# A change to a kernel

A Trainium2 kernel in raw Bass. Each change is traced through the code before it is run; then its result is given, and at the end why.

## The kernel

This version passes the check below. Parts that the changes do not touch are left out, as marked.

~~~python
from contextlib import ExitStack
import concourse.bass as bass
from concourse import mybir
P = 128
F32 = mybir.dt.float32
F32R = mybir.dt.float32r
I32 = mybir.dt.int32
U16 = mybir.dt.uint16
BF16 = mybir.dt.bfloat16
ALU = mybir.AluOpType
ACT = mybir.ActivationFunctionType
AX = mybir.AxisListType
ds = bass.ds
FAR = 1.0e30
EPS = 1.0e-5
# ... lines 16 to 21 stand in the diff
        self.const = sem("pre_const")
        self.zeros = sem("pre_zeros")
        self.rows = sem("pre_rows")
        self.rows2 = sem("pre_rows2")
        self.floats = sem("pre_floats")
        self.turned = sem("pre_turned")
        self.extremes = sem("pre_extremes")
        self.extremes_turned = sem("pre_extremes_turned")
        self.best = sem("pre_best")
        self.row = sem("pre_row")
# ... lines 32 to 40 stand in the diff
        self.chain = sem("pre_chain")
class AdjSems:
    def __init__(self, sem):
        self.self_hot = sem("adj_self_hot")
        self.hot = sem("adj_hot")
        self.mm = sem("adj_mm")
        self.evac = sem("adj_evac")
        self.turned = sem("adj_turned")
        self.copied = sem("adj_copied")
# ... lines 50 to 54 left out
        self.dinv = sem("adj_dinv")
# ... lines 56 to 59 left out
        self.root = sem("ln0_root")
        self.norm = sem("ln0_norm")
        self.act = sem("ln0_act")
        self.chain = sem("ln0_chain")
# ... lines 64 to 73 stand in the diff
        self.mm = sem("rel_mm")
        self.ybuf = sem("rel_ybuf")
        self.yout = sem("rel_yout")
# ... lines 77 to 83 stand in the diff
        self.low = sem("sum_low")
        self.mm = sem("sum_mm")
        self.yhigh = sem("sum_yhigh")
        self.ylow = sem("sum_ylow")
        self.ymm = sem("sum_ymm")
        self.ofree = sem("sum_ofree")
# ... lines 90 to 94 left out
        self.turned = sem(f"{name}_turned")
# ... lines 96 to 103 left out
class Transform:
    def __init__(self, sems, first, tiles):
        self.copied, self.turned, self.high, self.low, self.mm, self.ohigh, self.ofree = sems
        self.first, self.last = first, first + tiles
class Aggregation:
# ... lines 109 to 115 stand in the diff
            self.norm, self.act = sem(f"{name}_norm"), sem(f"{name}_act")
        if residual and normed:
            self.stat, self.root = sem(f"{name}_stat"), sem(f"{name}_root")
# ... lines 119 to 122 left out
def gnn_stack(nc, A, out):
    x, src, dst, rel = A["x"], A["src"], A["dst"], A["edge_type_34"]
    N, D = x.shape
    E = src.shape[0]
    NR = A["L1_gnn_W_rel"].shape[0]
    KB = D // P
    KG = KB // 2
    HF = D // 2
    NT = -(-N // P)
    NP = NT * P
    EC = -(-E // P)
    ECP = -(-(EC + QUAD - 1) // QUAD) * QUAD
# ... lines 135 to 145 stand in the diff
    messages = nc.dram_tensor("messages", (YROWS, D), F32).ap()
    inv_table = nc.dram_tensor("inv_table", (NP * NR, 1), F32).ap()
    with ExitStack() as ctx:
        def sb(name, shape, dt):
            return ctx.enter_context(nc.sbuf_tensor(name, shape, dt))
        def sem(name):
            return ctx.enter_context(nc.semaphore(name))
        adj = sb("adj", [P, NT, NP], U16)
        h_act = sb("h_act", [P, NT, D], F32)
        xw = sb("xw", [P, 2, NT, D], F32R)
        w_a = sb("w_a", [P, 2, KB, D], F32R)
        w_raw = sb("w_raw", [P, KB, D], F32)
        agg_w = sb("agg_w", [P, 2, NT, P], F32R)[:]
        h_t = sb("h_t", [P, 2, KB, P], F32R)
        rows = sb("rows", [P, 4, D], F32)
        bias = rows[:, 3, :]
        iota_n = sb("iota_n", [P, NP], U16)
        ident = sb("ident", [P, P], F32)
        ones = sb("ones", [P, P], F32)
        ident_bf = sb("ident_bf", [P, P], BF16)
        ones_r = sb("ones_r", [P, 2], F32R)
        consts = sb("consts", [P, 3], F32)
# ... lines 168 to 179 stand in the diff
        ctl_col = sb("ctl_col", [1, NT], I32)
        ctl_low = sb("ctl_low", [1, 1], I32)
        deg = sb("deg", [P, NT], F32)
        dinv = sb("dinv", [P, NT], F32)
        att = sb("att", [P, 2, NT], F32)
        att_two = sb("att_two", [P, 2, 1], F32)
        seg_max = sb("seg_max", [P, 2, NT], F32)
        stats = sb("stats", [P, 2, 6], F32)
# ... lines 188 to 200 stand in the diff
        raw_flat = w_raw[:].rearrange("p k d -> p (k d)")
        n_eq = NR * ECP
        run_count = h_flat[:, 0:n_eq]
        eq_rel = raw_flat[:, 0:n_eq // 2].bitcast(BF16)
        eq_tile = h_flat[:, 0:NT * ECP].rearrange("p (t j) -> p t j", t=NT)
        eq_work = h_flat[:, NT * ECP:2 * NT * ECP].rearrange("p (t j) -> p t j", t=NT)
# ... lines 207 to 217 left out
            return xtile if n in ("L2a", "L2b") else rows[:, u, :]
# ... lines 219 to 231 left out
        work_f = h_flat[:, work0 + ECP:work0 + 2 * ECP]
        col_no = h_flat[:, work0 + 2 * ECP:work0 + 3 * ECP]
        before = h_flat[:, work0 + 3 * ECP:work0 + 3 * ECP + P]
        ps = ctx.enter_context(nc.psum_tensor("ps", [P, 8, 512], F32))
# ... lines 236 to 239 left out
        def turn_group(g):
            return ps[:, turn_bank[g], 0:2 * P]
        def acc_out(u):
            return ps[:, 2 + 2 * u:4 + 2 * u, 0:HF]
        def halves(ap):
            return ap.rearrange("p (h n) -> p h n", h=2)
# ... lines 246 to 251 stand in the diff
        x_land = [sem(f"x_land{u}") for u in range(2)]
        x_copy, zeroed = sem("x_copy"), sem("zeroed")
        rec_slot = [sem(f"rec_slot{k}") for k in range(4)]
        rec_back = sem("rec_back")
        inv_store = sem("inv_store")
        turn_taken = sem("turn_taken")
        C = AdjSems(sem)
        LN = NormSems(sem)
        STAGES = ("L0a", "L0b", "L1", "L2a", "L2b", "L3")
        t_sems = [sem(f"t_{n}") for n in ("copied", "turned", "high", "low", "mm", "ohigh", "ofree")]
        g_sems = [sem(f"g_{n}") for n in ("high", "low", "mm", "ofree")]
        RESID = ("L0b", "L1", "L2b", "L3")
        T = {n: Transform(t_sems, i * NT, NT) for i, n in enumerate(STAGES)}
        G = {n: Aggregation(sem, "g" + n, g_sems, i * NT, NT, n in RESID, n != "L3", n in ("L2a", "L2b"))
             for i, n in enumerate(STAGES)}
        S = {n: ScoreSems(sem, "s" + n) for n in ("L2a", "L2b")}
        R = RelSems(sem)
        y_store = [sem(f"y_store{u}") for u in range(2)]
        Q = SumSems(sem)
        y_land = [sem(f"y_land{b}") for b in range(QUAD)]
        block = ctx.enter_context(nc.Block())
        BIAS = {"L0a": "L0_gnn_b1", "L0b": "L0_gnn_b2", "L1": "L1_gnn_b_gcn", "L2a": "L2_gnn_b1", "L2b": "L2_gnn_b2",
# ... lines 274 to 277 left out
        BH = NT // 2
# ... lines 279 to 290 left out
        def column(c0, q, q0, k, last=ECP - 1):
# ... lines 292 to 302 left out
        def _(sp):
# ... lines 304 to 314 left out
            at = E
            while at < ECP * P:
                n = min(ECP * P - at, 3 * 80)
# ... lines 318 to 324 stand in the diff
                  .then_inc(w_land[h], 16)
            def dense_weights(n, w):
# ... lines 327 to 335 stand in the diff
                    sp.wait_ge(T[n].turned, KG * T[n].last)
                    sp.dma_start(x_place(n, 0), x_state[0:P, :]).then_inc(x_land[0], 16)
                def one(t, u, more, _):
                    xtile = x_place(n, u)
                    if more or n in S:
# ... lines 341 to 365 left out
            sp.wait_ge(C.inv, NT)
            sp.dma_start(inv_table.rearrange("(t p r) a -> p t (r a)", p=P, r=NR), inv_cnt).then_inc(inv_store, 16)
            sp.wait_ge(x_copy, 16)
            sp.wait_ge(zeroed, 16 * 3)
            sp.wait_ge(C.turned, NT)
            for u in range(2):
                sp.dma_start(rows[:, 1 + u, :], x_state[u * P:(u + 1) * P, :]).then_inc(x_land[u], 16)
            with sp.Fori(1, NT // 2) as i:
                for u in range(2):
# ... lines 375 to 383 stand in the diff
            with sp.Fori(1, NR) as r:
                for h in range(2):
                    sp.wait_ge(w_low, r * 2 + (w_no["rel"] * 2 - 1 + h))
                    sp.dma_start(w_raw[:, 3 * h:3 * h + 3, :],
                                 w_rel[ds(r, 1), 3 * h * P:3 * (h + 1) * P, :].rearrange("a (k p) d -> p (a k) d", p=P))\
# ... lines 389 to 395 stand in the diff
                    for b in range(QUAD):
                        j = column(c0, q, q0, b)
                        sp.wait_ge(Q.ylow, q * QUAD + b + 1)
                        sp.dma_start(w_raw[:, b, :], messages[ds(j * P, P), :])\
                          .then_inc(y_land[b], 16)
# ... lines 401 to 407 stand in the diff
                sp.wait_ge(G[last].ofree, G[last].last + 2)
                if n == "L2a":
                    sp.wait_ge(G[last].norm, NT)
# ... lines 411 to 423 stand in the diff
        def _(pool):
            pool.memset(stage_b, -1).then_inc(pre.pads, 1)
            pool.memset(agg_f, 0.0).then_inc(pre.zeros, 1)
            pool.memset(ident[:], 0.0).then_inc(pre.const, 1)
            pool.memset(before[:], 1.0).then_inc(pre.const, 1)
            pool.memset(ones[:], 1.0).then_inc(pre.const, 1)
            pool.memset(ones_r[:].bitcast(F32), 1.0).then_inc(pre.const, 1)
            pool.memset(consts[:, 0:1], EPS).then_inc(pre.const, 1)
            pool.memset(consts[:, 1:2], FAR).then_inc(pre.const, 1)
            pool.iota(consts[:, 2:3], pattern=[[1, 1]], base=CH, channel_multiplier=RC,
                      allow_small_or_imprecise_dtypes=True).then_inc(pre.const, 1)
            pool.iota(iota_n[:], pattern=[[1, NP]], base=0, channel_multiplier=0,
                      allow_small_or_imprecise_dtypes=True).then_inc(pre.const, 1)
            pool.iota(node_of[:], pattern=[[P, NT]], base=0, channel_multiplier=1,
                      allow_small_or_imprecise_dtypes=True).then_inc(pre.const, 1)
            pool.iota(col_no, pattern=[[1, ECP]], base=0, channel_multiplier=0,
                      allow_small_or_imprecise_dtypes=True).then_inc(pre.const, 1)
            pool.iota(col_up, pattern=[[1, ECP]], base=1, channel_multiplier=0,
# ... lines 442 to 458 stand in the diff
                pool.wait_ge(rec_slot[k], 16 * turn)
                pool.sem_inc(turn_taken, 1)
                pool.tensor_copy(rec_stage[:, k, :], rec_out[:, ds(j, 1), :].rearrange("p a w -> p (a w)"))\
                    .then_inc(pre.rec_copy, 1)
                pool.wait_ge(pre.rec_copy, j + 1)
                pool.sem_inc(turn_taken, 1)
                pool.indirect_dma_start(out=records, out_offset=bass.IndirectOffsetOnAxis(rec_stage[:, k, 0:1], 0),
                                        in_=rec_stage[:, k, 1:3], in_offset=None).then_inc(rec_slot[k], 16)
            with pool.Fori(0, (EC - 1) // 4) as i:
                for k in range(4):
                    put(4 * i + k, k, i)
            for j in range((EC - 1) // 4 * 4, EC):
                put(j, j % 4, j // 4)
            for k in range(4):
# ... lines 473 to 520 stand in the diff
            def split_high(n, slot, after, count):
                act.wait_ge(after, count)
                for h in range(2):
                    act.wait_ge(w_land[h], n * 16 + 16)
                    act.activation(w_slot[slot][:, 0, 3 * h:3 * h + 3, :], w_raw[:, 3 * h:3 * h + 3, :], ACT.Copy)\
                       .then_inc(w_high, 1)
            def turn_high(s, t, busy):
                for g in range(KG):
                    act.wait_ge(s.turned, KG * t + (g + 1))
                    if busy:
                        act.wait_ge(s.mm, KG * t + (g + 1 - KG))
                    act.activation(h_t[:, 0, 2 * g:2 * g + 2, :], turn_group(g).rearrange("p (k n) -> p k n", k=2), ACT.Copy)\
                       .then_inc(s.high, 1)
            def transform(n):
                s = T[n]
                turn_high(s, s.first, False)
                def one(t, u, more, _):
# ... lines 538 to 542 left out
                    if n in S:
                        act.wait_ge(S[n].kept, t + 1)
                        act.wait_ge(S[n].best, 2 * t)
                        for k in range(2):
                            act.activation(pen[:, k, :], adj[:, ds(t, 1), k * (NP // 2):(k + 1) * (NP // 2)]
                                           .rearrange("p a n -> p (a n)"), ACT.Relu,
                                           bias=consts[:, 1:2], scale=-FAR).then_inc(S[n].pen, 1)
# ... lines 550 to 556 left out
            def agg_gcn(n):
                g = G[n]
                def high(t, busy):
# ... lines 560 to 571 left out
            def agg_gat(n, following):
                g, s = G[n], S[n]
                def weights(t, busy):
                    act.wait_ge(s.row, t + 1)
                    for k in range(2):
                        if busy:
                            act.wait_ge(g.low, 2 * t + (2 * g.first + k - 1))
                        for b in range(BH):
                            ins = act.activation(logit[k][:, b, :], score_row(t, 0), ACT.Identity,
                                                 bias=att_s[:, BH * k + b:BH * k + b + 1])
# ... lines 582 to 585 left out
                    for k in range(2):
                        act.wait_ge(s.mask, 2 * t + (k + 1))
                        if busy:
                            act.wait_ge(g.mm, 2 * t + (2 * g.first + k - 1))
                        act.activation(agg_w[:, 0, BH * k:BH * (k + 1), :], logit[k], ACT.Copy).then_inc(g.high, 1)
                act.wait_ge(s.turned, 1)
                weights(0, False)
                split_high(w_no[following], 0, T[n].mm, KG * T[n].last)
                def one(t, u, more, _):
                    if more:
                        weights(t + 1, True)
# ... lines 597 to 603 stand in the diff
                act.wait_ge(C.turned, t)
                act.activation(adj_t, ps_flat[:, 0:NP], ACT.Copy, accum_out=deg[:, ds(t, 1)]).then_inc(C.evac, 1)
                act.wait_ge(C.turned, t + 1)
                act.activation(adj[:, :, ds(t * P, P)], ps_flat[:, 3 * 512:3 * 512 + NP].rearrange("p (s d) -> p s d", d=P),
                               ACT.Copy).then_inc(C.copied, 1)
            act.wait_ge(C.evac, NT)
            act.activation(small[:, 7, 0:NT], deg[:], ACT.Sqrt).then_inc(C.root, 1)
            split_high(w_no["L0a"], 0, C.evac, NT)
            tile_pairs(act, lambda t, u, more, _: root_and_relu(LN, t, True))
            transform("L0a")
            split_high(w_no["L0b"], 0, T["L0a"].mm, KG * T["L0a"].last)
            agg_gcn("L0a")
            transform("L0b")
            split_high(w_no["rel"], 0, T["L0b"].mm, KG * T["L0b"].last)
# ... lines 618 to 635 stand in the diff
                    act.wait_ge(Q.mm, KG * t)
                    act.activation(h_t[:, 0, 2 * g:2 * g + 2, :], turn_group(g).rearrange("p (k n) -> p k n", k=2), ACT.Copy)\
                       .then_inc(Q.high, 1)
            def sum_tile(t, more):
                q0, q1, c0 = quads(act, t)
                with act.Fori(q0, q1) as q:
                    for k in range(QUAD):
                        act.wait_ge(y_land[k], q * 16 + 16)
                        act.wait_ge(Q.ymm, q * QUAD + (k + 1))
# ... lines 645 to 660 left out
            agg_gcn("L3")
        @block.vector
        def _(dve):
            done = [0]
            def link(ins):
                done[0] += 1
# ... lines 667 to 674 stand in the diff
            def turn_low(s, t):
                for g in range(KG):
                    dve.wait_ge(s.high, KG * t + (g + 1))
                    dve.tensor_tensor(h_t[:, 1, 2 * g:2 * g + 2, :], turn_group(g).rearrange("p (k n) -> p k n", k=2),
                                      h_t[:, 0, 2 * g:2 * g + 2, :].bitcast(F32), ALU.subtract).then_inc(s.low, 1)
            def transform(n):
                s = T[n]
                def copy(t, u):
                    dve.tensor_copy(rows[:, u, :], tile_rows(h_act, t)).then_inc(s.copied, 1)
# ... lines 684 to 689 left out
                def one(t, u, more, two):
# ... lines 691 to 696 left out
                    ins = dve.scalar_tensor_tensor(
                        halves(tile_rows(xw[:, 1], t)), acc_out(u), 1.0 if n in S else dinv[:, ds(t, 1)],
                        halves(tile_rows(xw[:, 0], t).bitcast(F32)), ALU.mult, ALU.subtract)
                    if n in S:
                        dve.wait_ge(S[n].kept, t + 1)
                        dve.sem_inc(turn_taken, 1)
                        for k in range(2):
                            ins = dve.tensor_tensor_reduce(halves(att_junk[k]), acc_out(u), halves(att_rows[k]),
                                                           1.0, 0.0, ALU.mult, ALU.add, att_two[:, k, :])
                    ins.then_inc(s.ofree, 1)
                    if n in S:
# ... lines 708 to 711 left out
                        for k in range(2):
                            at = slice(k * (NP // 2), (k + 1) * (NP // 2))
# ... lines 714 to 731 left out
            def finish(n, t, u):
# ... lines 733 to 739 left out
                ins = dve.scalar_tensor_tensor(halves(tile_rows(h_act, t)), acc_out(u), scale, halves(bias),
# ... lines 741 to 756 left out
            def agg_gcn(n):
                g = G[n]
                def low(t):
                    for k in range(2):
                        dve.wait_ge(g.high, 2 * t + (2 * g.first + k + 1))
                        b = slice(BH * k, BH * (k + 1))
                        dve.tensor_tensor(agg_w[:, 1, b, :], adj[:, b, ds(t * P, P)], agg_f[:, 0, b, :], ALU.subtract)\
                           .then_inc(g.low, 1)
# ... lines 765 to 771 stand in the diff
                    finish(n, t, u)
                tile_pairs(dve, one)
            def agg_gat(n, following):
                g, s = G[n], S[n]
                dve.wait_ge(s.turned, 1)
# ... lines 777 to 782 left out
                def weights(t):
# ... lines 784 to 797 left out
                    for k in range(2):
                        dve.wait_ge(g.high, 2 * t + (2 * g.first + k + 1))
                        b = slice(BH * k, BH * (k + 1))
                        dve.tensor_tensor(agg_w[:, 1, b, :], logit[k], agg_f[:, 0, b, :], ALU.subtract).then_inc(g.low, 1)
                diagonals(0)
                weights(0)
# ... lines 804 to 810 stand in the diff
                    if two:
                        dve.wait_ge(s.row, t + 2)
# ... lines 813 to 819 stand in the diff
            dve.wait_ge(pre.rows2, 96)
            dve.tensor_copy(float_b, stage_b).then_inc(pre.floats, 1)
            dve.wait_ge(pre.turned, 1)
            dve.tensor_copy(edge[:, :, 0:P], ps[:, 0, 0:3 * P].rearrange("p (a n) -> p a n", a=3))
            link(dve.tensor_copy(edge[:, :, P:ECP], ps[:, 1, 0:96].rearrange("p (a n) -> p a n", a=3)))
# ... lines 825 to 829 left out
            for k, cols in enumerate((col_up, col_down)):
                link(dve.tensor_tensor(eq_work, eq_tile, cols.unsqueeze(1).broadcast_to([P, NT, ECP]), ALU.mult))
                ins = dve.tensor_reduce(small[:, 0, NT * k:NT * (k + 1)], eq_work, AX.X, ALU.max)
# ... lines 833 to 856 left out
            upto, own, n_ch, c_end, c_beg, base = (small[:, 2 + k, 0:NR] for k in range(6))
# ... lines 858 to 861 left out
            ahead, total = ps[:, 4, 0:NR], ps[:, 4, 64:64 + NR]
# ... lines 863 to 868 left out
            link(dve.tensor_tensor(c_beg, c_end, n_ch, ALU.subtract))
            link(dve.scalar_tensor_tensor(base, c_beg, float(P), ahead, ALU.mult, ALU.add))
            link(dve.tensor_scalar(base, base, -1.0, None, ALU.add))
            link(dve.tensor_tensor(base[:, 1:NR], base[:, 1:NR], upto[:, 0:NR - 1], ALU.subtract))
            link(dve.tensor_tensor(run3, run3, base.unsqueeze(2).broadcast_to([P, NR, ECP]), ALU.add))
            link(dve.tensor_tensor(run_count, run_count, eq_rel, ALU.mult))
# ... lines 875 to 888 stand in the diff
            link(dve.tensor_copy(place_i, work_f))
            dve.tensor_scalar(lane_i, place_i, P - 1, None, ALU.bitwise_and)
            link(dve.tensor_scalar(chunk_i, place_i, 7, None, ALU.arith_shift_right))
            dve.tensor_copy(lane_f, lane_i)
            link(dve.tensor_copy(chunk_f, chunk_i))
            link(dve.scalar_tensor_tensor(lane_f, lane_f, float(RC), chunk_f, ALU.mult, ALU.add))
            link(dve.tensor_scalar(chunk_f, edge[:, 2, :], 0.0, consts[:, 2:3], ALU.is_lt, ALU.mult))
# ... lines 896 to 902 stand in the diff
                dve.wait_ge(C.turned, t)
                dve.tensor_scalar(self_hot[:, 0:NP], iota_n[:], node_of[:, ds(t, 1)], None, ALU.is_equal)\
                   .then_inc(C.self_hot, 1)
                q0, q1, c0 = quads(dve, t)
                with dve.Fori(q0, q1) as q:
                    for k in range(QUAD):
                        j = column(c0, q, q0, k)
                        o = oh[:, k % 2]
                        dve.wait_ge(C.mm, q * QUAD + (k + 1))
# ... lines 912 to 934 left out
            transform("L0a")
            split_low(w_no["L0b"], 0)
            agg_gcn("L0a")
            dve.wait_ge(G["L0a"].act, NT)
            transform("L0b")
            split_low(w_no["rel"], 0)
# ... lines 941 to 963 stand in the diff
            dve.tensor_copy(rows[:, 0, :], tile_rows(h_act, 0)).then_inc(Q.copied, 1)
            turn_low(Q, 0)
            def sum_tile(t, more):
                if more:
                    dve.wait_ge(Q.turned, KG * t + KG)
                    dve.tensor_copy(rows[:, 0, :], tile_rows(h_act, t + 1)).then_inc(Q.copied, 1)
                q0, q1, c0 = quads(dve, t)
# ... lines 971 to 1000 left out
        def _(pe):
            def turn(s, tile):
                for g in range(KG):
                    for k in (2 * g, 2 * g + 1):
                        ins = pe.transpose(turn_out(k), tile[:, k * P:(k + 1) * P], ident[:])
                    ins.then_inc(s.turned, 1)
            def products(s, t, g, w, acc, stop):
                pe.wait_ge(s.low, KG * t + (g + 1))
                for k in (2 * g, 2 * g + 1):
                    for a, b in ((0, 0), (0, 1), (1, 0)):
                        for h in range(2):
                            ins = pe.matmul(acc(h), h_t[:, a, k, :], w[:, b, k, h * HF:(h + 1) * HF],
# ... lines 1013 to 1030 left out
            def aggregate(n):
# ... lines 1032 to 1036 left out
                def rows_of_scores(t):
                    pe.wait_ge(S[n].diag, t + 1)
                    for which in range(2):
                        ins = pe.matmul(score_row(t, which), ones[:], diag[:, which * P:(which + 1) * P], start=True, stop=True)
                    ins.then_inc(S[n].row, 1)
                if gat:
                    s = S[n]
                    pe.wait_ge(s.best, 2 * NT)
                    for t in range(NT):
                        ins = pe.transpose(ps_flat[:, t * P:(t + 1) * P], low_best[:, t * P:(t + 1) * P], ident[:])
                    ins.then_inc(s.turned, 1)
                    rows_of_scores(0)
                def one(t, u, more, _):
                    if gat and more:
                        rows_of_scores(t + 1)
                    for k in range(2):
# ... lines 1053 to 1055 left out
                        def block_products(b, parts):
                            for a, c in parts:
                                first, last = b == 0 and a == 0 and c == 0, b == NT - 1 and (gat and a == 1 or not gat and c == 1)
                                for h in range(2):
                                    ins = pe.matmul(ps[:, 2 + 2 * u + h, 0:HF], agg_w[:, a, b, :],
                                                    xw[:, c, b, h * HF:(h + 1) * HF], start=first, stop=last,
                                                    skip_group_check=True)
                                if gat and c == 0:
                                    ins = pe.matmul(ps[:, 2 + 2 * u, HF:HF + 2], agg_w[:, a, b, :], ones_r[:],
# ... lines 1065 to 1067 left out
                        if gat:
                            for b in blocks:
                                ins = block_products(b, ((0, 0), (0, 1), (1, 0)))
                        else:
                            block_products(blocks[0], ((0, 0), (0, 1)))
                            with pe.If(low_parts > 0):
                                for b in blocks:
                                    block_products(b, ((1, 0),))
                            for b in blocks[1:]:
# ... lines 1077 to 1083 stand in the diff
                ins = pe.transpose(ps[:, 1, a * 32:(a + 1) * 32], float_b[:, a, :], ident[0:32, 0:32])
            ins.then_inc(pre.turned, 1)
            pe.wait_ge(pre.extremes, 1)
            pe.transpose(ps[0:2 * NT, 2, 0:P], small[:, 0, 0:2 * NT], ident[:]).then_inc(pre.extremes_turned, 1)
            pe.wait_ge(pre.best, 1)
            pe.matmul(ps[0:1, 3, 0:2 * NT], small[0:2 * NT, 1, 0:1], ident[0:2 * NT, 0:2 * NT], start=True, stop=True)\
# ... lines 1090 to 1097 left out
            with pe.Fori(0, NT) as t:
# ... lines 1099 to 1105 left out
                with pe.Fori(q0, q1) as q:
                    for k in range(QUAD):
                        pe.wait_ge(C.hot, q * QUAD + (k + 1))
                        for lo, hi in cuts:
                            ins = pe.matmul(ps_flat[:, lo:hi], oh[:, k % 2, 0:P], oh[:, k % 2, P + lo:P + hi],
# ... lines 1111 to 1114 left out
                for b in range(NT):
                    ins = pe.transpose(ps_flat[:, 3 * 512 + b * P:3 * 512 + (b + 1) * P], adj_t[:, b * P:(b + 1) * P], ident[:])
# ... lines 1117 to 1128 left out
            with pe.Fori(0, NR // 2) as i:
                for u in range(2):
# ... lines 1131 to 1133 left out
                    c0, c1 = bounds(pe, ctl_rel, r, CH)
# ... lines 1135 to 1149 left out
            def sum_tile(t, more):
# ... lines 1151 to 1159 left out
                with pe.Fori(q0, q1) as q:
                    for k in range(QUAD):
                        pe.wait_ge(Q.ylow, q * QUAD + (k + 1 + QUAD))
                        for b in range(2):
                            for h in range(2):
                                ins = pe.matmul(rel_acc(t)(h), agg_w[:, 0, k, :], y_part[:, b, k, h * HF:(h + 1) * HF],
# ... lines 1166 to 1191 left out
~~~

## The check

Each version is built for the chip and then run in the instruction-level simulator with its race detector on. The run must end, and the outputs must be finite and agree with the reference within bounds. A version can fail by a data race, a semaphore race, a deadlock, NaN or inf, wrong values, a read of memory that it has not written, or a refusal by the build. The simulator fills memory that was never written with NaN and refuses most reads of bytes that still belong to an earlier tile.

## Change 1, to the kernel above

~~~diff
--- before.py
+++ after.py
@@ -16,6 +16,7 @@
 SLOPE = 0.2
 HIGH_EXACT = 4096
 QUAD = 4
+RING = 4
 class EdgeSems:
     def __init__(self, sem):
         self.pads = sem("pre_pads")
@@ -32,9 +33,7 @@
         self.tot = sem("pre_tot")
         self.prefix = sem("pre_prefix")
         self.tile_ctl = sem("pre_tile_ctl")
-        self.rel_ctl = sem("pre_rel_ctl")
         self.eq_done = sem("pre_eq_done")
-        self.filled = sem("pre_filled")
         self.recs = sem("pre_recs")
         self.rec_ready = sem("pre_rec_ready")
         self.rec_copy = sem("pre_rec_copy")
@@ -64,10 +63,11 @@
 class RelSems:
     def __init__(self, sem):
         self.addr = sem("rel_addr")
-        self.got = sem("rel_got")
+        self.got = [sem(f"rel_got{k}") for k in range(RING)]
+        self.ready = sem("rel_ready")
         self.wgot = sem("rel_wgot")
-        self.wkept = sem("rel_wkept")
         self.copied = sem("rel_copied")
+        self.whigh = sem("rel_whigh")
         self.turned = sem("rel_turned")
         self.high = sem("rel_high")
         self.low = sem("rel_low")
@@ -77,7 +77,6 @@
         self.stored = sem("rel_stored")
 class SumSems:
     def __init__(self, sem):
-        self.bias = sem("sum_bias")
         self.copied = sem("sum_copied")
         self.turned = sem("sum_turned")
         self.high = sem("sum_high")
@@ -109,7 +108,6 @@
     def __init__(self, sem, name, sems, first, tiles, residual, normed, attention):
         self.high, self.low, self.mm, self.ofree = sems
         self.first, self.last = first, first + tiles
-        self.bias = sem(f"{name}_bias")
         if residual:
             self.xin, self.xadd, self.xout = sem(f"{name}_xin"), sem(f"{name}_xadd"), sem(f"{name}_xout")
         if normed:
@@ -135,11 +133,12 @@
     EFULL = E // P
     ELAST = E - EFULL * P
     CH = NR + (E - 1) // P
-    CH += CH % 2
+    CH = -(-CH // RING) * RING
     RC = CH + 1
-    YROWS = ECP * P + P
+    RIN = RC + RING + 1
+    YROWS = ECP * P + 2 * P
     LASTROWS = N - (NT - 1) * P
-    assert D % (2 * P) == 0 and NT % 2 == 0 and NR % 2 == 0 and KB == 6 and ELAST > 0
+    assert D % (2 * P) == 0 and NT % 2 == 0 and NR % 2 == 0 and KB == 6 and ELAST > 0 and RIN % 2 == 0
     x_state = nc.dram_tensor("x_state", (NP, D), F32).ap()
     h_table = nc.dram_tensor("h_table", (NP, D), F32).ap()
     records = nc.dram_tensor("records", (P * RC, 2), I32).ap()
@@ -168,12 +167,12 @@
         node_of = sb("node_of", [P, NT], F32)
         edge = sb("edge", [P, 3, ECP], F32)
         rec_out = sb("rec_out", [P, ECP, 3], I32)
-        rec_in = sb("rec_in", [P, RC + 2, 2], I32)
+        rec_in = sb("rec_in", [P, RIN, 2], I32)
         rec_stage = sb("rec_stage", [P, 4, 3], I32)
         at_flat = rec_stage[:].rearrange("p a w -> p (a w)")
-        gather_at, w_at, scatter_at = at_flat[:, 0:1], at_flat[:, 1:2], at_flat[:, 2:4]
-        w_got = at_flat[:, 4:5].bitcast(F32)
-        w_index = sb("w_index", [P, RC + 2], I32)
+        gather_at, scatter_at = at_flat[:, 0:RING], at_flat[:, RING:2 * RING]
+        w_index = sb("w_index", [P, ECP], I32)
+        w_edge = rec_out[:].rearrange("p a w -> p (a w)")[:, 0:ECP].bitcast(F32)
         ctl_rel = sb("ctl_rel", [1, NR + 2], I32)
         ctl_half = sb("ctl_half", [1, 2], I32)
         ctl_quad = sb("ctl_quad", [1, NT + 1], I32)
@@ -188,13 +187,14 @@
         mv = sb("mv", [P, 5], F32)
         att_s, att_d = att[:, 0, :], att[:, 1, :]
         agg_f = agg_w.bitcast(F32)
-        w_edge = w_index[:].bitcast(F32)
         n_small = NR + 6
         small = bias[:, 0:8 * n_small].rearrange("p (a n) -> p a n", a=8)
         smalli = bias[:, 8 * n_small:10 * n_small].bitcast(I32).rearrange("p (a n) -> p a n", a=2)
         inv_cnt = bias[:, 10 * n_small:10 * n_small + NT * NR].rearrange("p (t r) -> p t r", t=NT)
         w_b = xw[:].rearrange("p a t d -> p (a t d)")[:, 0:2 * KB * D].rearrange("p (a k d) -> p a k d", a=2, k=KB)
         w_slot = [w_a[:], w_b]
+        xw_tail = xw[:].rearrange("p a t d -> p (a t d)")[:, 2 * KB * D:]
+        x_ring = xw_tail[:, 0:RING * D].bitcast(F32).rearrange("p (a d) -> p a d", a=RING)
         y_part = xw[:, :, 0:QUAD, :]
         h_flat = h_act[:].rearrange("p t d -> p (t d)")
         rows_flat = rows[:].rearrange("p a d -> p (a d)")
@@ -246,6 +246,8 @@
         LIST = ["L0a", "L0b"] + ["rel"] * NR + ["root", "L1", "L2a", "L2b", "L3"]
         w_no = {n: LIST.index(n) for n in ("L0a", "L0b", "rel", "root", "L1", "L2a", "L2b", "L3")}
         w_land = [sem(f"w_land{h}") for h in range(2)]
+        bias_land = sem("bias_land")
+        BIAS_ORDER = ("L0a", "L0b", "sum", "L1", "L2a", "L2b", "L3")
         w_high = sem("w_high")
         w_low = sem("w_low")
         pre = EdgeSems(sem)
@@ -318,7 +320,7 @@
                 sp.dma_start(messages[at:at + n, :].rearrange("(p r) d -> p r d", r=3), zero_rows[0:n // 3, :, :])\
                   .then_inc(zeroed, 16)
                 at += n
-            sp.wait_ge(pre.filled, 1)
+            sp.wait_ge(pre.const, 17)
             sp.dma_start(records.rearrange("(p c) w -> p c w", p=P), rec_in[:, 0:RC, :]).then_inc(pre.recs, 16)
             def half_weights(h, w):
                 sp.dma_start(w_raw[:, 3 * h:3 * h + 3, :], w[3 * h * P:3 * (h + 1) * P, :].rearrange("(k p) d -> p k d", p=P))\
@@ -327,9 +329,9 @@
                 for h in range(2):
                     sp.wait_ge(w_low, 2 * n - 1 + h)
                     half_weights(h, w)
-            def bias_row(name, signal, after, count):
+            def bias_row(name, after, count):
                 sp.wait_ge(after, count)
-                sp.dma_start(bias, A[name].rearrange("(a d) -> a d", a=1).broadcast_to([P, D])).then_inc(signal, 16)
+                sp.dma_start(bias, A[name].rearrange("(a d) -> a d", a=1).broadcast_to([P, D])).then_inc(bias_land, 16)
             def residual_tiles(n):
                 g = G[n]
                 if n not in S:
@@ -375,9 +377,9 @@
                     sp.wait_ge(LN.norm, 2 * i + (u - 1))
                     sp.dma_start(rows[:, 1 + u, :], x_state[ds(i * (2 * P) + u * P, P), :]).then_inc(x_land[u], 16)
             sp.wait_ge(inv_store, 16)
-            bias_row(BIAS["L0a"], G["L0a"].bias, C.dinv, 1)
+            bias_row(BIAS["L0a"], C.dinv, 1)
             dense_weights(w_no["L0b"], A[DENSE["L0b"]])
-            bias_row(BIAS["L0b"], G["L0b"].bias, G["L0a"].ofree, G["L0a"].last + 2)
+            bias_row(BIAS["L0b"], G["L0a"].ofree, G["L0a"].last + 2)
             w_rel = A["L1_gnn_W_rel"]
             dense_weights(w_no["rel"], w_rel[0])
             residual_tiles("L0b")
@@ -389,7 +391,7 @@
                       .then_inc(w_land[h], 16)
             dense_weights(w_no["root"], A[DENSE["root"]])
             sp.wait_ge(w_low, 2 * (w_no["root"] + 1))
-            bias_row("L1_gnn_b_rgcn", Q.bias, R.stored, 1)
+            bias_row("L1_gnn_b_rgcn", R.stored, 1)
             with sp.Fori(0, NT) as t:
                 q0, q1, c0 = quads(sp, t)
                 with sp.Fori(q0, q1) as q:
@@ -401,7 +403,7 @@
             sp.wait_ge(Q.ofree, NT + 2)
             for h in range(2):
                 half_weights(h, A[DENSE["L1"]])
-            bias_row(BIAS["L1"], G["L1"].bias, Q.ofree, NT + 2)
+            bias_row(BIAS["L1"], Q.ofree, NT + 2)
             dense_weights(w_no["L2a"], A[DENSE["L2a"]])
             residual_tiles("L1")
             for n, last, nxt in (("L2a", "L1", "L2b"), ("L2b", "L2a", "L3")):
@@ -411,13 +413,13 @@
                 for k, part in enumerate(("src", "dst")):
                     a = A[f"L2_gnn_att_{part}{1 if n == 'L2a' else 2}"]
                     sp.dma_start(att_rows[k], a.rearrange("(a d) -> a d", a=1).broadcast_to([P, D])).then_inc(S[n].att_row, 16)
-                bias_row(BIAS[n], G[n].bias, T[n].ofree, T[n].last + 2)
+                bias_row(BIAS[n], T[n].ofree, T[n].last + 2)
                 sp.wait_ge(S[n].turned, 1)
                 dense_weights(w_no[nxt], A[DENSE[nxt]])
                 if n == "L2b":
                     sp.wait_ge(S[n].best, 2 * NT)
                     residual_tiles(n)
-            bias_row(BIAS["L3"], G["L3"].bias, G["L2b"].ofree, G["L2b"].last + 2)
+            bias_row(BIAS["L3"], G["L2b"].ofree, G["L2b"].last + 2)
             sp.wait_ge(G["L2b"].norm, NT)
             residual_tiles("L3")
         @block.gpsimd
@@ -442,17 +444,14 @@
                       allow_small_or_imprecise_dtypes=True).then_inc(pre.const, 1)
             pool.iota(col_down, pattern=[[-1, ECP]], base=ECP, channel_multiplier=0,
                       allow_small_or_imprecise_dtypes=True).then_inc(pre.const, 1)
-            pool.memset(w_index[:], 0).then_inc(pre.const, 1)
-            pool.wait_ge(pre.const, 13)
+            pool.wait_ge(pre.const, 12)
             pool.affine_select(out=ident[:], in_=ident[:], compare_op=ALU.not_equal, fill=1.0, base=0,
                                pattern=[[-1, P]], channel_multiplier=1).then_inc(pre.const, 1)
             pool.affine_select(out=before[:], in_=before[:], compare_op=ALU.is_gt, fill=0.0, base=0,
                                pattern=[[1, P]], channel_multiplier=-1).then_inc(pre.const, 1)
             pool.memset(rec_in[:, :, 0:1], 0).then_inc(pre.const, 1)
-            pool.iota(rec_in[:, :, 1:2], pattern=[[0, RC + 2], [1, 1]], base=ECP * P, channel_multiplier=1).then_inc(pre.const, 1)
+            pool.iota(rec_in[:, :, 1:2], pattern=[[0, RIN // 2], [P, 2], [1, 1]], base=ECP * P, channel_multiplier=1).then_inc(pre.const, 1)
             pool.iota(rec_out[:, :, 2:3], pattern=[[P, ECP], [1, 1]], base=0, channel_multiplier=1).then_inc(pre.const, 1)
-            pool.wait_ge(pre.const, 18)
-            pool.sem_inc(pre.filled, 1)
             pool.wait_ge(pre.recs, 16)
             pool.wait_ge(pre.rec_ready, 1)
             def put(j, k, turn):
@@ -473,48 +472,50 @@
                 pool.wait_ge(rec_slot[k], 16 * len(range(k, EC, 4)))
             pool.dma_start(rec_in[:, 0:RC, :], records.rearrange("(p c) w -> p c w", p=P)).then_inc(rec_back, 16)
             pool.wait_ge(inv_store, 16)
+            pool.memset(w_edge[:, EC:ECP], 0.0).then_inc(R.addr, 1)
+            for j in range(EC):
+                pool.indirect_dma_start(out=w_edge[:, j:j + 1], out_offset=None, in_=inv_table,
+                                        in_offset=bass.IndirectOffsetOnAxis(w_index[:, j:j + 1], 0)).then_inc(R.wgot, 16)
             pool.wait_ge(rec_back, 16)
             pool.wait_ge(G["L0b"].table, 16 * NT)
             pool.wait_ge(G["L0b"].xout, 16 * NT)
-            def gather(c, copied):
-                pool.tensor_copy(gather_at, rec_in[:, ds(c, 1), 0:1].rearrange("p a w -> p (a w)")).then_inc(R.addr, 1)
-                pool.tensor_copy(w_at, w_index[:, ds(c, 1)]).then_inc(R.addr, 1)
-                pool.wait_ge(R.addr, copied)
+            def gather(c, k, copies):
+                pool.tensor_copy(gather_at[:, k:k + 1], rec_in[:, ds(c, 1), 0:1].rearrange("p a w -> p (a w)"))\
+                    .then_inc(R.addr, 1)
+                pool.wait_ge(R.addr, copies)
                 pool.sem_inc(turn_taken, 1)
-                pool.indirect_dma_start(out=rows[:, 1, :], out_offset=None, in_=h_table,
-                                        in_offset=bass.IndirectOffsetOnAxis(gather_at, 0)).then_inc(R.got, 16)
-                pool.indirect_dma_start(out=w_got, out_offset=None, in_=inv_table,
-                                        in_offset=bass.IndirectOffsetOnAxis(w_at, 0)).then_inc(R.wgot, 16)
-            def keep(c):
-                pool.wait_ge(R.wgot, c * 16 + 16)
-                pool.sem_inc(turn_taken, 1)
-                pool.tensor_copy(w_edge[:, ds(c, 1)], w_got).then_inc(R.wkept, 1)
-                pool.wait_ge(R.wkept, c + 1)
-                pool.sem_inc(turn_taken, 1)
-                pool.wait_ge(R.copied, c + 1)
-                pool.sem_inc(turn_taken, 1)
-            gather(0, 2)
-            keep(0)
-            gather(1, 4)
-            pairs = pool.value_load(ctl_half[0:1, 0:1], min_val=1, max_val=CH // 2)
-            with pool.Fori(0, pairs) as i:
-                for u in range(2):
-                    c = 2 * i + u
-                    keep(c + 1)
-                    gather(c + 2, 3 * c + 6)
-                    pool.wait_ge(y_store[u], 16 * i)
+                pool.indirect_dma_start(out=x_ring[:, k, :], out_offset=None, in_=h_table,
+                                        in_offset=bass.IndirectOffsetOnAxis(gather_at[:, k:k + 1], 0)).then_inc(R.got[k], 16)
+            for c in range(RING - 1):
+                gather(c, c, c + 2)
+            for c in range(RING - 2):
+                pool.wait_ge(R.got[c], 16)
+                pool.sem_inc(R.ready, 1)
+            fours = pool.value_load(ctl_half[0:1, 0:1], min_val=1, max_val=CH // RING)
+            with pool.Fori(0, fours) as i:
+                for k in range(RING):
+                    c = RING * i + k
+                    u, ahead, near = k % 2, (k + RING - 1) % RING, (k + RING - 2) % RING
+                    pool.wait_ge(R.copied, c)
+                    pool.sem_inc(turn_taken, 1)
+                    gather(c + (RING - 1), ahead, 2 * c + (RING + 1))
+                    pool.wait_ge(R.got[near], 16 * i + (16 if k < 2 else 32))
+                    pool.sem_inc(R.ready, 1)
+                    pool.wait_ge(y_store[u], 32 * i + 16 * (k // 2))
                     pool.sem_inc(R.ybuf, 1)
-                    pool.tensor_copy(scatter_at[:, u:u + 1], rec_in[:, ds(c, 1), 1:2].rearrange("p a w -> p (a w)"))\
+                    pool.tensor_copy(scatter_at[:, k:k + 1], rec_in[:, ds(c, 1), 1:2].rearrange("p a w -> p (a w)"))\
                         .then_inc(R.addr, 1)
-                    pool.wait_ge(R.addr, 3 * c + 7)
+                    pool.wait_ge(R.addr, 2 * c + (RING + 2))
                     pool.sem_inc(turn_taken, 1)
                     pool.wait_ge(R.yout, c + 3)
                     pool.sem_inc(turn_taken, 1)
-                    pool.indirect_dma_start(out=messages, out_offset=bass.IndirectOffsetOnAxis(scatter_at[:, u:u + 1], 0),
+                    pool.indirect_dma_start(out=messages, out_offset=bass.IndirectOffsetOnAxis(scatter_at[:, k:k + 1], 0),
                                             in_=rows[:, 2 + u, :], in_offset=None).then_inc(y_store[u], 16)
-            for s, n, more in ((y_store[0], 16, 0), (y_store[1], 16, 0), (R.got, 32, 32), (R.wgot, 32, 32)):
-                pool.wait_ge(s, pairs * n + more)
+            for sm, n, more in ((y_store[0], 32, 0), (y_store[1], 32, 0), (R.got[0], 16, 16), (R.got[1], 16, 16),
+                                (R.got[2], 16, 16), (R.got[3], 16, 0)):
+                pool.wait_ge(sm, fours * n + more)
                 pool.sem_inc(turn_taken, 1)
+            pool.wait_ge(R.wgot, 16 * EC)
             pool.sem_inc(R.stored, 1)
         @block.scalar
         def _(act):
@@ -597,7 +598,7 @@
                     root_and_relu(g, t, n in RESID)
                 tile_pairs(act, one)
             act.wait_ge(pre.tile_ctl, 2)
-            act.wait_ge(pre.const, 18)
+            act.wait_ge(pre.const, 17)
             with act.Fori(0, NT) as t:
                 q1 = act.value_load(ctl_quad[0:1, ds(t + 1, 1)], min_val=0, max_val=QMAX)
                 act.wait_ge(C.mm, q1 * QUAD + 2)
@@ -618,18 +619,35 @@
             agg_gcn("L0b")
             act.sem_inc(R.yout, 2)
             act.wait_ge(G["L0b"].mm, 2 * G["L0b"].last)
+            def rel_split(r, slot, first):
+                for p in range(first, first + 2):
+                    act.wait_ge(w_land[p // 3], r * 16 + (w_no["rel"] * 16 + 16))
+                    act.activation(w_slot[slot][:, 0, p, :], w_raw[:, p, :], ACT.Copy).then_inc(R.whigh, 1)
+            def rel_out(c):
+                act.wait_ge(R.mm, c * KG + KG)
+                act.wait_ge(R.ybuf, c + 1)
+                act.activation(rows[:, ds(c % 2 + 2, 1), :].rearrange("p a (h n) -> p (a h) n", h=2),
+                               ps[:, ds(c % 2 * 2 + 2, 2), 0:HF], ACT.Copy).then_inc(R.yout, 1)
+            def rel_high(c, g):
+                act.wait_ge(R.turned, KG * c + (g + 1))
+                act.wait_ge(R.mm, KG * c + (g + 1 - KG))
+                act.activation(h_t[:, 0, 2 * g:2 * g + 2, :], turn_group(g).rearrange("p (k n) -> p k n", k=2), ACT.Copy)\
+                   .then_inc(R.high, 1)
             turn_high(R, 0, False)
             with act.Fori(0, NR // 2) as i:
                 for u in range(2):
                     r = 2 * i + u
                     c0, c1 = bounds(act, ctl_rel, r, CH)
-                    split_high(r + (w_no["rel"] + 1), 1 - u, R.mm, c0 * KG)
-                    with act.Fori(c0, c1) as c:
-                        turn_high(R, c + 1, True)
-                        act.wait_ge(R.mm, c * KG + KG)
-                        act.wait_ge(R.ybuf, c + 1)
-                        act.activation(rows[:, ds(c % 2 + 2, 1), :].rearrange("p a (h n) -> p (a h) n", h=2),
-                                       ps[:, ds(c % 2 * 2 + 2, 2), 0:HF], ACT.Copy).then_inc(R.yout, 1)
+                    for g in range(KG):
+                        rel_high(c0 + 1, g)
+                        if g < KG - 1:
+                            rel_split(r + 1, 1 - u, 2 * g)
+                    rel_out(c0)
+                    rel_split(r + 1, 1 - u, 4)
+                    with act.Fori(c0 + 1, c1) as c:
+                        for g in range(KG):
+                            rel_high(c + 1, g)
+                        rel_out(c)
             def root_high(t):
                 for g in range(KG):
                     act.wait_ge(Q.turned, KG * t + (g + 1))
@@ -667,8 +685,9 @@
                 ins.then_inc(pre.chain, 1)
                 dve.wait_ge(pre.chain, done[0])
             def split_low(n, slot):
+                at = n if n <= w_no["rel"] else n - NR
                 for h in range(2):
-                    dve.wait_ge(w_high, n * 2 + (h + 1))
+                    dve.wait_ge(w_high, at * 2 + (h + 1))
                     w = w_slot[slot]
                     dve.tensor_tensor(w[:, 1, 3 * h:3 * h + 3, :], w_raw[:, 3 * h:3 * h + 3, :],
                                       w[:, 0, 3 * h:3 * h + 3, :].bitcast(F32), ALU.subtract).then_inc(w_low, 1)
@@ -765,7 +784,7 @@
                 low(0)
                 if n == STAGES[0]:
                     dve.sem_inc(g.ofree, 2)
-                dve.wait_ge(g.bias, 16)
+                dve.wait_ge(bias_land, 16 * (BIAS_ORDER.index(n) + 1))
                 def one(t, u, more, _):
                     if more:
                         low(t + 1)
@@ -804,7 +823,7 @@
                 dve.wait_ge(s.row, 1)
                 diagonals(1)
                 split_low(w_no[following], 0)
-                dve.wait_ge(g.bias, 16)
+                dve.wait_ge(bias_land, 16 * (BIAS_ORDER.index(n) + 1))
                 def one(t, u, more, two):
                     if more:
                         weights(t + 1)
@@ -813,7 +832,7 @@
                         diagonals(t + 2)
                     finish(n, t, u)
                 tile_pairs(dve, one)
-            dve.wait_ge(pre.const, 18)
+            dve.wait_ge(pre.const, 17)
             dve.tensor_copy(ident_bf[:], ident[:]).then_inc(pre.floats, 1)
             dve.wait_ge(pre.rows, 48)
             dve.tensor_copy(float_a, stage_a).then_inc(pre.floats, 1)
@@ -875,14 +894,13 @@
             dve.sem_inc(pre.eq_done, 1)
             link(dve.tensor_reduce(work_f, run_count.rearrange("p (r j) -> p j r", j=ECP), AX.X, ALU.add))
             half_i, half_f = smalli[0:1, 1, 0:1], small[0:1, 1, 1:2]
-            link(dve.tensor_scalar(half_f, c_end[0:1, NR - 1:NR], 1.0, None, ALU.add))
+            link(dve.tensor_scalar(half_f, c_end[0:1, NR - 1:NR], float(RING - 1), None, ALU.add))
             link(dve.tensor_copy(half_i, half_f))
-            link(dve.tensor_scalar(ctl_half[0:1, 0:1], half_i, 1, None, ALU.arith_shift_right))
+            link(dve.tensor_scalar(ctl_half[0:1, 0:1], half_i, 2, None, ALU.arith_shift_right))
             link(dve.tensor_copy(half_f, ctl_half[0:1, 0:1]))
             dve.memset(ctl_rel[0:1, 0:1], 0)
             dve.tensor_copy(ctl_rel[0:1, 1:NR], c_end[0:1, 0:NR - 1])
-            dve.tensor_scalar(ctl_rel[0:1, NR:NR + 1], half_f, 2.0, None, ALU.mult).then_inc(pre.rel_ctl, 1)
-            dve.wait_ge(pre.rel_ctl, 1)
+            link(dve.tensor_scalar(ctl_rel[0:1, NR:NR + 1], half_f, float(RING), None, ALU.mult))
             lane_i, lane_f = work_i, h_flat[:, 0:ECP]
             chunk_i, chunk_f = h_flat[:, ECP:2 * ECP].bitcast(I32), h_flat[:, 2 * ECP:3 * ECP]
             place_i = h_flat[:, 3 * ECP:4 * ECP].bitcast(I32)
@@ -896,7 +914,7 @@
             dve.tensor_tensor(rec_out[:, :, 0], lane_f, chunk_f, ALU.add)
             dve.tensor_scalar(rec_out[:, :, 1], edge[:, 0, :], 0.0, None, ALU.max)
             link(dve.scalar_tensor_tensor(work_f, edge[:, 1, :], float(NR), edge[:, 2, :], ALU.mult, ALU.add))
-            dve.tensor_scalar(w_index[:, 0:ECP], work_f, 0.0, None, ALU.max).then_inc(pre.rec_ready, 1)
+            dve.tensor_scalar(w_index[:], work_f, 0.0, None, ALU.max).then_inc(pre.rec_ready, 1)
             dve.wait_ge(pre.rec_ready, 1)
             link(dve.memset(self_hot[:, NP:NP + NR], 0.0))
             with dve.Fori(0, NT) as t:
@@ -941,23 +959,40 @@
             agg_gcn("L0b")
             def copy_rows(c):
                 dve.wait_ge(R.turned, KG * c)
-                dve.wait_ge(R.got, 16 * c + 16)
-                dve.tensor_copy(rows[:, 0, :], rows[:, 1, :]).then_inc(R.copied, 1)
-            dve.wait_ge(R.got, 16)
-            dve.tensor_copy(rows[:, 0, :], rows[:, 1, :]).then_inc(R.copied, 1)
+                dve.wait_ge(R.ready, c + 1)
+                dve.tensor_copy(rows[:, 0, :], x_ring[:, ds(c % RING, 1), :].rearrange("p a d -> p (a d)")).then_inc(R.copied, 1)
+            def rel_low(c, g):
+                dve.wait_ge(R.high, KG * c + (g + 1))
+                dve.tensor_tensor(h_t[:, 1, 2 * g:2 * g + 2, :], turn_group(g).rearrange("p (k n) -> p k n", k=2),
+                                  h_t[:, 0, 2 * g:2 * g + 2, :].bitcast(F32), ALU.subtract).then_inc(R.low, 1)
+            def rel_split(r, slot, first):
+                w = w_slot[slot]
+                for p in range(first, first + 2):
+                    dve.wait_ge(R.whigh, r * KB + (p + 1 - KB))
+                    ins = dve.tensor_tensor(w[:, 1, p, :], w_raw[:, p, :], w[:, 0, p, :].bitcast(F32), ALU.subtract)
+                    if p % 3 == 2:
+                        ins.then_inc(w_low, 1)
+            dve.wait_ge(R.ready, 1)
+            dve.tensor_copy(rows[:, 0, :], x_ring[:, 0, :]).then_inc(R.copied, 1)
             turn_low(R, 0)
             copy_rows(1)
             with dve.Fori(0, NR // 2) as i:
                 for u in range(2):
                     r = 2 * i + u
                     c0, c1 = bounds(dve, ctl_rel, r, CH)
-                    split_low(r + (w_no["rel"] + 1), 1 - u)
-                    with dve.Fori(c0, c1) as c:
-                        turn_low(R, c + 1)
+                    for g in range(KG):
+                        rel_low(c0 + 1, g)
+                        if g < KG - 1:
+                            rel_split(r + 1, 1 - u, 2 * g)
+                    copy_rows(c0 + 2)
+                    rel_split(r + 1, 1 - u, 4)
+                    with dve.Fori(c0 + 1, c1) as c:
+                        for g in range(KG):
+                            rel_low(c + 1, g)
                         copy_rows(c + 2)
             chunks = dve.value_load(ctl_rel[0:1, NR:NR + 1], min_val=1, max_val=CH)
             dve.wait_ge(R.copied, chunks + 2)
-            dve.wait_ge(Q.bias, 16)
+            dve.wait_ge(bias_land, 16 * (BIAS_ORDER.index("sum") + 1))
             dve.wait_ge(G["L0b"].act, NT)
             dve.sem_inc(Q.ofree, 2)
             dve.sem_inc(Q.ylow, QUAD)
@@ -1077,7 +1112,7 @@
                                 ins = block_products(b, ((0, 0), (0, 1)))
                         ins.then_inc(g.mm, 1)
                 tile_pairs(pe, one)
-            pe.wait_ge(pre.const, 18)
+            pe.wait_ge(pre.const, 17)
             pe.wait_ge(pre.floats, 3)
             for a in range(3):
                 pe.transpose(ps[:, 0, a * P:(a + 1) * P], float_a[:, a, :], ident[:])
~~~

### Trace

1. The diff in order.
- `RING = 4`. `rel_ctl`, `filled`, `wkept`, `sum_bias` and the per-stage bias semaphores go. `got` becomes four, and `ready`, `whigh` and `bias_land` are new.
- `CH` rounds to a multiple of 4, `RIN = CH + 6`, and `YROWS` gains P rows.
- `gather_at`/`scatter_at` have four columns each, `w_index` is [P, ECP], `w_edge` lies over `rec_out`, and `x_ring` lies over the tail of `xw`.
- SP: `pre.const` 17, and `bias_row` on `bias_land`.
- Pool: constant counts, alternating dummy rows, edge weights gathered up front, a ring of row gathers.
- ACT/DVE: relation weights split in sixths between turn groups, `split_low` renumbered, `ctl_half` shifted by 2.

2. Does `pre.const` still add up? The memsets are ident, before, ones, ones_r, EPS and FAR, which is 6. The iotas are consts, iota_n, node_of, col_no, col_up and col_down, also 6. The wait for 12 fits. Two affine_selects, the memset and two iotas give 17. Pool no longer waits for its own last ones, but it waits on `pre.recs`, whose DMA SP issues after 17. Its later `rec_out` reads are therefore ordered.

3. The dummy-row iota: `RIN = CH + 6` is even, and [[0, RIN/2],[P,2],[1,1]] names RIN values: column c gets ECP*P + p + P*(c%2). The highest row is ECP*P + 2P - 1, inside `YROWS`. Chunks c and c+2 share dummy rows, and `y_store[u]` is waited in between. Chunks c and c+1 now differ.

4. `w_edge` over `rec_out`: can the memset or gathers overwrite records still being copied out? Each `put` waits `pre.rec_copy, j + 1`, and after the last one no copy reads `rec_out`. The indirect DMAs read `rec_stage`, and all `rec_slot` counts are waited before the pool goes on. Columns 0..EC-1 come from DMAs indexed by `w_index`, written before `pre.rec_ready`. Columns EC:ECP come from the memset, nonempty since ECP >= EC+3. `inv_table` is covered by `inv_store`. Many DMAs share `R.wgot`, which the Trainium skill's DMA page warns about for intermediate counts, but the only wait is the full total `16 * EC`, before `R.stored`. The y loads on SP follow that.

5. `R.addr`: memset 1, gather(0) 2, gather(1) 3, gather(2) 4, with waits of 2, 3, 4. Trip c=0: gather(3) makes 5 against `2*c+5` = 5, and the scatter copy 6 against 6. Trip c=1: 7 and 8 match. Trip c=9: 23 and 24 match 2*9+5 and 2*9+6.

6. The ring's completion counts. At c=4i+k, `near` is the slot of chunk c+2. For k=0,1 that is use i of slots 2,3, so 16i+16; for k=2,3 it is use i+1 of slots 0,1, so 16i+32. Slot 3 is issued at k=0, waited at k=1 and reissued at the next k=0, so no two DMAs share a live semaphore. Prelude `ready` is 2, and trip c makes it c+3. `copy_rows(c+2)` needs c+3, so it matches. At the end, gathers 0..4f+2 give slots 0,1,2 f+1 uses and slot 3 f; the closing waits say 16f+16 three times and 16f. Stores are 2f per buffer, 32f.

7. Overwrites in the ring. gather(c+3) writes the slot of chunk c-1, after `R.copied >= c`, which means chunk c-1 has been copied. `gather_at` of that slot was last read by gather c-1, waited at trip c-3. `scatter_at[k]` was read by store c-4, and `y_store[u] >= 32i+16*(k//2)` covers all c//2 earlier stores of that parity.

8. Memory for `x_ring`: `xw` holds 2*NT*D, `w_b` takes 12D and the ring 4D, so NT >= 8 is needed. The literal 96 = 3*32 gives ECP = 160; NT is not printed as a number. NT = 8 would fit exactly; a smaller NT would fail the slice or rearrange. Nothing printed suggests smaller. Does anything still read `xw` at the first gather? Pool waits all `table` and `xout` stores of L0b, which follow every L0b aggregation product. `y_part` at NT = 8 uses 0:4D and 8D:12D, off the ring, and runs after `R.stored` in any case.

9. Control values: `(c_end + 3) >> 2` fours, at most CH/4; `ctl_rel[NR]` is fours*4, and link replaces `rel_ctl`. Largest gathered column is CH+2 < RIN, written by the fill. The copied DMA covers 0:RC.

10. ACT and DVE now take chunk c0 outside the loop. Could a relation have no chunk? The `n_ch` lines are left out. The bound `CH = NR + (E-1)//P` is exactly the maximum of the sum of max(1, ceil(n/P)), the form in which each relation owns at least one. With two or more chunks, `Fori(c0 + 1, c1)` takes the rest, and the counts still agree.

11. The removed wait `R.mm, c0 * KG` protected slot 1-u. `rel_high(c0+1, 0)` waits KG*(c0+1)+1-KG = KG*c0+1, which is stronger and precedes the first sixth. DVE's low part follows `R.whigh`: r=1, p=0 needs 1, and p=5 needs 6. `w_low` rises at p=2 and p=5, two per relation, as SP's `r*2+3+h` expects. `w_land` for r is 16r+48, equal to the old n*16+16 with n=r+2.

12. Is there a cycle? At c0 ACT does high g0, sixths 0,1, high g1, sixths 2,3, high g2, output, sixths 4,5. DVE runs the matching lows in the same order. high g needs product g of chunk c0, whose weights were finished in relation r-1. Half 1 of weight r+1 was loaded after the `w_low` that DVE gave in relation r-1. `rel_out(c0)` needs `ybuf` c0+1; pool gives it after gather c0+3, `got` for c0+2 and the `y_store` wait, needing `copied` c0 and work of earlier chunks. DVE's copy c0+2 needs ready c0+3 from the same trip, before pool's `yout` wait. No loop closes. PE's body is partly left out, and its semaphores keep their meanings.

13. `w_high` counts 6 after rel 0; root goes through `whigh`. For L1, n-NR = 3, so waits are 7 and 8, correct.

14. `bias_land`: each row after the first is issued after the preceding stage's frees or `R.stored`, by which time DVE has passed the earlier count. Sum waits 48, L1 64, L3 112, in the order of issue.

15. All counts and overlays traced agree. The riskiest new access is the gather into `x_ring`, closed by `pool.wait_ge(R.copied, c)` and the L0b table waits. Residual risk lies in unseen lines and in the iota pattern's shape. A pass is forecast.

Verdict before the run: it passes the check (chance of passing: 83 in 100).

### Result

The version passed the check.

## Why change 1 passed

A near version failed with a data race:

~~~text
RaceCondition: Single-core race (core 0)
WRITE(messages) without proper synchronization with prior op WRITE(messages) that updates y_store1 to 1360, but this WRITE only waited on y_store1 >= 1344. Both are SDMA packets (numbered per (queue, engine) ring, over the whole run, in the order their producers registered them): prior is packet #657 on SWDGE queue 0 (qPoolDynamic) engine 8; current is packet #659 on SWDGE queue 0 (qPoolDynamic) engine 8: same ring (engine 8), but no packet from #657 up to (not including) #659 carries DMB or WB, and a bit on the later packet itself orders nothing before it. Remedy: DMB or WB on the earlier pac [cut]
[cut]
~~~

From that version to this one:

~~~diff
--- before.py
+++ after.py
@@ -136,7 +136,8 @@
     CH = -(-CH // RING) * RING
     RC = CH + 1
-    YROWS = ECP * P + P
+    RIN = RC + RING + 1
+    YROWS = ECP * P + 2 * P
     LASTROWS = N - (NT - 1) * P
-    assert D % (2 * P) == 0 and NT % 2 == 0 and NR % 2 == 0 and KB == 6 and ELAST > 0
+    assert D % (2 * P) == 0 and NT % 2 == 0 and NR % 2 == 0 and KB == 6 and ELAST > 0 and RIN % 2 == 0
     x_state = nc.dram_tensor("x_state", (NP, D), F32).ap()
     h_table = nc.dram_tensor("h_table", (NP, D), F32).ap()
@@ -167,5 +168,5 @@
         edge = sb("edge", [P, 3, ECP], F32)
         rec_out = sb("rec_out", [P, ECP, 3], I32)
-        rec_in = sb("rec_in", [P, RC + RING, 2], I32)
+        rec_in = sb("rec_in", [P, RIN, 2], I32)
         rec_stage = sb("rec_stage", [P, 4, 3], I32)
         at_flat = rec_stage[:].rearrange("p a w -> p (a w)")
@@ -450,5 +451,5 @@
                                pattern=[[1, P]], channel_multiplier=-1).then_inc(pre.const, 1)
             pool.memset(rec_in[:, :, 0:1], 0).then_inc(pre.const, 1)
-            pool.iota(rec_in[:, :, 1:2], pattern=[[0, RC + RING], [1, 1]], base=ECP * P, channel_multiplier=1).then_inc(pre.const, 1)
+            pool.iota(rec_in[:, :, 1:2], pattern=[[0, RIN // 2], [P, 2], [1, 1]], base=ECP * P, channel_multiplier=1).then_inc(pre.const, 1)
             pool.iota(rec_out[:, :, 2:3], pattern=[[P, ECP], [1, 1]], base=0, channel_multiplier=1).then_inc(pre.const, 1)
             pool.wait_ge(pre.recs, 16)
~~~

The easiest place to break was the padding of the scatter. Lanes without an edge keep the row that the iota put into `rec_in`. Store c waits only on its own parity's semaphore, `y_store[u]` at `32 * i + 16 * (k // 2)`, so stores c-1 and c may be in flight together.

In the near version every column's dummy row was ECP*P + p, so two neighbouring padded chunks wrote one row. The message fits: `y_store[1]` at 1344 is the wait of chunk 169 (i = 42, k = 1), whose store brings it to 1360. The current write is then likely chunk 170, which waits on `y_store[0]`.

Here `[P, 2]` in the iota adds P for odd columns, `YROWS` grows to `2 * P`, and the even `RIN` lets the pattern fill every column. Chunks c and c+2 still share rows, and the `y_store[u]` wait covers them.

The starting kernel had the shared dummy rows too and passed. Likely its rounding to two chunks left no neighbours padded in one lane, while adding `RING - 1` and the shift by 2 add filler chunks (not run apart). The ordering rule is in the message, and the Trainium skill's DMA page agrees: the same engine or queue does not order two DMAs.

On a chip. No chip run of this version is shown, and a pass in the simulator leaves that open.

The trace in hindsight. The forecast was right. Step 3 decided it: "Chunks c and c+1 now differ", with c and c+2 covered by `y_store[u]`; step 7 recounts that wait as all c//2 earlier stores of the parity. Neither of these steps is false. Step 15 names the gather into `x_ring` as the riskiest access; the near run points to the dummy rows instead. Step 8 rested on NT, which is not printed as a number, and on unprinted `table` lines; step 10 on the left-out `n_ch` lines; step 12 on PE's body, partly left out. The pass settles for this run that the NT overlay fits, that the iota pattern builds, and that no cycle forms.

To carry over. When a change adds filler chunks to a scatter with alternating buffers and one semaphore per buffer, check that padding lanes of stores that may be in flight together name different destination rows.
